# A change to a kernel

A Trainium2 kernel in raw Bass. Each change is traced through the code before it is run; then its result is given, and at the end why.

## The inputs

From the reference program:

~~~python
kernel_name = 'mk_perceiver_d4_seqx_r4_58e76d'
~~~

The reference program's inputs, by name, type and shape:

~~~text
x: float32 [8, 64, 256]
ctx_1024: float32 [8, 1601, 256]
mask_BxS2_bf1: bool [8, 1601]
mask_1x1xSxS2_fk1: float32 [1, 1, 64, 1601]
mask_BxSxS2_ff0: float32 [8, 64, 1601]
L0_xattn_ln_x_g: float32 [256]
L0_xattn_ln_x_b: float32 [256]
L0_xattn_ln_l_g: float32 [256]
L0_xattn_ln_l_b: float32 [256]
L0_xattn_qn_g: float32 [64]
L0_xattn_kn_g: float32 [64]
L0_xattn_Wq: float32 [256, 1024]
L0_xattn_Wkv: float32 [256, 2048]
L0_xattn_Wout: float32 [1024, 256]
L0_xattn_bout: float32 [256]
L0_attn_Wq: float32 [256, 256]
L0_attn_bq: float32 [256]
L0_attn_Wk: float32 [256, 256]
L0_attn_bk: float32 [256]
L0_attn_Wv: float32 [256, 256]
L0_attn_bv: float32 [256]
L0_attn_Wo: float32 [256, 256]
L0_attn_bo: float32 [256]
L0_ffn_Wr: float32 [256, 8]
L0_ffn_br: float32 [8]
L0_ffn_W1: float32 [8, 256, 256]
L0_ffn_b1: float32 [8, 256]
L0_ffn_W2: float32 [8, 256, 256]
L0_ffn_b2: float32 [8, 256]
L1_xattn_wq: float32 [256, 256]
L1_xattn_bq: float32 [256]
L1_xattn_wk: float32 [256, 256]
L1_xattn_bk: float32 [256]
L1_xattn_wv: float32 [256, 256]
L1_xattn_bv: float32 [256]
L1_xattn_wo: float32 [256, 256]
L1_xattn_bo: float32 [256]
L1_attn_ln_g: float32 [256]
L1_attn_ln_b: float32 [256]
L1_attn_f_in_w: float32 [1024, 256]
L1_attn_f_conv_w: float32 [512, 4]
L1_attn_f_conv_b: float32 [512]
L1_attn_f_xproj_w: float32 [96, 512]
L1_attn_f_dt_w: float32 [512, 64]
L1_attn_f_dt_b: float32 [512]
L1_attn_f_Alog: float32 [512, 16]
L1_attn_f_D: float32 [512]
L1_attn_f_out_w: float32 [256, 512]
L1_attn_b_in_w: float32 [1024, 256]
L1_attn_b_conv_w: float32 [512, 4]
L1_attn_b_conv_b: float32 [512]
L1_attn_b_xproj_w: float32 [96, 512]
L1_attn_b_dt_w: float32 [512, 64]
L1_attn_b_dt_b: float32 [512]
L1_attn_b_Alog: float32 [512, 16]
L1_attn_b_D: float32 [512]
L1_attn_b_out_w: float32 [256, 512]
L1_ffn_gate_w: float32 [8, 256]
L1_ffn_gate_b: float32 [8]
L1_ffn_w1: float32 [8, 256, 1024]
L1_ffn_b1: float32 [8, 1024]
L1_ffn_w3: float32 [8, 256, 1024]
L1_ffn_b3: float32 [8, 1024]
L1_ffn_w2: float32 [8, 512, 256]
L1_ffn_b2: float32 [8, 256]
L1_ffn_sw1: float32 [256, 1024]
L1_ffn_sb1: float32 [1024]
L1_ffn_sw3: float32 [256, 1024]
L1_ffn_sb3: float32 [1024]
L1_ffn_sw2: float32 [512, 256]
L1_ffn_sb2: float32 [256]
L2_xattn_Wq: float32 [256, 256]
L2_xattn_Wk: float32 [256, 256]
L2_xattn_Wv: float32 [256, 256]
L2_attn_in_proj_w: float32 [512, 256]
L2_attn_conv_w: float32 [256, 4]
L2_attn_conv_b: float32 [256]
L2_attn_x_proj_w: float32 [33, 256]
L2_attn_A_log: float32 [256, 16]
L2_attn_D_param: float32 [256]
L2_attn_out_proj_w: float32 [256, 256]
L2_ffn_Wr: float32 [256, 8]
L2_ffn_br: float32 [8]
L2_ffn_W1: float32 [8, 256, 1024]
L2_ffn_b1: float32 [8, 1024]
L2_ffn_W2: float32 [8, 1024, 256]
L2_ffn_b2: float32 [8, 256]
L3_xattn_Wq: float32 [256, 256]
L3_xattn_bq: float32 [256]
L3_xattn_Wk: float32 [256, 256]
L3_xattn_bk: float32 [256]
L3_xattn_Wv: float32 [256, 256]
L3_xattn_bv: float32 [256]
L3_xattn_Wp: float32 [256, 256]
L3_xattn_bp: float32 [256]
L3_attn_Wq: float32 [256, 256]
L3_attn_Wk: float32 [256, 64]
L3_attn_Wv: float32 [256, 64]
L3_attn_Wo: float32 [256, 256]
L3_ffn_W_qkv: float32 [256, 768]
L3_ffn_b_qkv: float32 [768]
L3_ffn_W_gate: float32 [256, 8]
L3_ffn_b_gate: float32 [8]
L3_ffn_W_experts: float32 [8, 256, 256]
L3_ffn_b_experts: float32 [8, 256]
~~~

## The kernel

This version passes the check below. Parts that the changes do not touch are left out, as marked.

~~~python
from contextlib import ExitStack, contextmanager
import numpy as np
import concourse.bass as bass
from concourse import mybir
P = 128
B, S, D = 8, 64, 256
N = B * S
NT = N // P
KT = D // P
CTX = 1601
CT = -(-CTX // P)
CLAST = CTX - (CT - 1) * P
# ... lines 13 to 49 left out
def turn(nc, out, tile, ident, carries_wait):
    if carries_wait:
        return nc.tensor.matmul(out, tile, ident, start=True, stop=True)
    return nc.tensor.transpose(out, tile, ident)
def take_wait(L, n=0):
    L.nc.vector.memset(L.unused[:, n:n + 1], 0.0)
class Layer:
    def __init__(self, nc, ctx, aps):
        self.nc, self.aps = nc, aps
        def sb(name, shape, dt=F32):
            return ctx.enter_context(nc.sbuf_tensor(name, shape, dt))
# ... lines 61 to 70 left out
        self.ident = self.const[:, C_IDENT:C_IDENT + P]
# ... lines 72 to 77 left out
        def sem(n):
            return ctx.enter_context(nc.semaphore(n))
# ... lines 80 to 122 left out
def psum4(nc, ctx, name):
    def pb(n, shape):
        return ctx.enter_context(nc.psum_tensor(name + n, shape, F32))
    return pb("wide", [P, 4, 512]), pb("bank4", [P, 512]), pb("bank5", [P, 512]), pb("bank67", [P, 2, 512])
def norm_vector(L, dve, chain, ln_stats_ready, rstd_ready, z_ready, x=None, z=None, nx=0):
# ... lines 128 to 142 left out
def norm_scalar(L, act, ln_stats_ready, rstd_ready, nx=0):
# ... lines 144 to 150 left out
def keep_busy(L, bank, n, cols=512):
    for _ in range(n):
        L.nc.tensor.matmul(bank[:, 0:cols], L.ident, L.const[:, 0:cols], start=True, stop=True)
def turn_tensor(L, pe, wide, zT_turned, z_ready=None, seen=0, z=None):
    nc = L.nc
    z = z or L.z
    for h in range(2):
        if z_ready is not None:
            pe.wait_ge(z_ready, seen + h + 1)
        for k in range(KT):
            for t in (2 * h, 2 * h + 1):
                c = k * 2 * P + (t % 2) * P
                last = nc.tensor.transpose(wide[:, h, c:c + P], z[:, t, k * P:(k + 1) * P], L.ident)
# ... lines 164 to 166 left out
def self_attention(L, nc, name, w, off, scale, bias_cols, mask, turn_out, w_ready):
    with ExitStack() as ctx:
        def sb(n, shape, dt=F32):
            return ctx.enter_context(nc.sbuf_tensor(name + n, shape, dt))
# ... lines 171 to 176 left out
        wq, wk, wv, wo = (w[:, o:o + KT * D].rearrange("p (k n) -> p k n", k=KT) for o in off)
        bq, bk, bv, bo = bias_cols or (None, None, None, None)
        qd = sb("q_of_head", [P, KT, B, 2, S])
# ... lines 180 to 206 left out
        turned = sem("probs_turned")
# ... lines 208 to 221 left out
        with nc.Block() as block:
# ... lines 223 to 305 left out
            def _(act):
# ... lines 307 to 330 left out
                def copy_turned(t):
                    act.wait_ge(turned, t + 1)
# ... lines 333 to 357 left out
            def _(pe):
# ... lines 359 to 363 left out
                for t in range(NT):
                    for k in range(KT):
                        last = nc.tensor.matmul(ps[:, 2 + t // 2, (t % 2) * D:(t % 2 + 1) * D],
                                                L.zT[:, k, t * P:(t + 1) * P], wv[:, k, :],
# ... lines 368 to 385 left out
                def turn_probs(t):
                    pe.wait_ge(probs_ready, t + 1)
                    for n in range(8):
                        last = nc.tensor.transpose(ps[:, 2 * t + n // 4, (n % 4) * P:(n % 4 + 1) * P],
                                                   sc[t][:, 2 * n:2 * n + 2, :].rearrange("p b s -> p (b s)"), L.ident)
                    last.then_inc(turned, 1)
# ... lines 392 to 402 left out
                def project(t):
                    pe.wait_ge(att_ready, KT * t + KT)
                    for k in range(KT):
                        att = aT[:, k, t * P:(t + 1) * P]
                        if turn_out:
                            last = nc.tensor.transpose(ps[:, 2 * t, k * P:(k + 1) * P], att, L.ident)
# ... lines 409 to 437 left out
def attention_and_experts(L, nc, w, w_ready, at):
    name, scale = "L3_ffn_", HD ** -0.5
    with ExitStack() as ctx:
        def sb(n, shape, dt=F32):
            return ctx.enter_context(nc.sbuf_tensor(name + n, shape, dt))
# ... lines 443 to 448 left out
        wq, wk, wv = (w[:, at[n]:at[n] + KT * D].rearrange("p (k n) -> p k n", k=KT) for n in ("Wq", "Wk", "Wv"))
# ... lines 450 to 458 left out
        T = (g3("logits"), g3("exp"), g3("probs"), sb("gate_max", [P, NT]), sb("gate_sum", [P, NT]), g3("top"),
             g3("top_index", U32), g3("top_index_f"), g3("chosen"), comb)
        combT = sb("combineT", [E, NT, P])
        qd = sb("q_of_head", [P, KT, B, 2, S])
# ... lines 463 to 489 left out
        turned = sem("probs_turned")
# ... lines 491 to 517 left out
        with nc.Block() as block:
# ... lines 519 to 609 left out
            def _(act):
# ... lines 611 to 628 left out
                def copy_turned(t):
                    act.wait_ge(turned, t + 1)
# ... lines 631 to 669 left out
            def _(pe):
# ... lines 671 to 680 left out
                for t in range(NT):
                    for k in range(KT):
                        last = nc.tensor.matmul(ps[:, 2 + t // 2, (t % 2) * D:(t % 2 + 1) * D],
                                                L.zT[:, k, t * P:(t + 1) * P], wv[:, k, :],
# ... lines 685 to 711 left out
                def turn_probs(t):
# ... lines 713 to 715 left out
                    for n in range(8):
                        b = 2 * (t % 2) + n // 4
                        last = nc.tensor.transpose(ps[:, b, (n % 4) * P:(n % 4 + 1) * P],
                                                   sc[t][:, 2 * n:2 * n + 2, :].rearrange("p b s -> p (b s)"), L.ident)
                    last.then_inc(turned, 1)
# ... lines 721 to 731 left out
                def project(t):
# ... lines 733 to 735 left out
                    for k in range(KT):
                        last = nc.tensor.matmul(out[:, k * P:(k + 1) * P], aT[:, k, t * P:(t + 1) * P], L.ident,
# ... lines 738 to 741 left out
                for t in range(NT):
                    last = nc.tensor.transpose(ps[0:E, 1, t * P:(t + 1) * P], comb[:, t, :], L.ident)
# ... lines 744 to 786 left out
def l2_xattn(L, nc, w, w_ready, at):
    name = "L2_xattn_"
    PAIRS = B // 2
    RING = 3
    FEAT = 4
    GROUPS = [(0, 4), (4, 4), (8, 4), (12, 1)]
    with ExitStack() as ctx:
        sems = []
        def sb(n, shape, dt=F32):
            return ctx.enter_context(nc.sbuf_tensor(name + n, shape, dt))
# ... lines 797 to 801 left out
        wq, wk, wv = (w[:, at[n]:at[n] + KT * D].rearrange("p (k n) -> p k n", k=KT) for n in ("Wq", "Wk", "Wv"))
# ... lines 803 to 837 left out
        with nc.Block() as block:
# ... lines 839 to 911 left out
            def _(act):
# ... lines 913 to 926 left out
                def copy_turned(u):
                    for g, (a, n) in enumerate(GROUPS):
                        r = tile_rows(a)
                        act.wait_ge(probs_turned, len(GROUPS) * u + g + 1)
# ... lines 931 to 940 left out
            def _(pe):
# ... lines 942 to 946 left out
                for n, (wt, src, bank) in enumerate(((wq, L.zT, 2), (wk, qT, 0))):
                    pe.wait_ge(q_ready, 2 * n)
                    for m in range(KT):
                        for k in range(KT):
                            last = nc.tensor.matmul(ps[:, bank + m, :], wt[:, k, m * P:(m + 1) * P],
# ... lines 952 to 968 left out
                def turn_weights(u):
                    pe.wait_ge(exp_ready, u + 1)
                    for g, (a, n) in enumerate(GROUPS):
                        if g >= 2:
                            pe.wait_ge(pT_ready, len(GROUPS) * u + g - 1)
                        for t in range(a, a + n):
                            r = tile_rows(t)
                            last = nc.tensor.transpose(ps[0:r, 4 + g % 2, (t - a) * P:(t - a + 1) * P],
                                                       sc[u % 2][:, t * P:t * P + r], L.ident)
                        last.then_inc(probs_turned, 1)
                def mix(u):
# ... lines 980 to 984 left out
                    for t in range(CT):
                        r = tile_rows(t)
                        pe.wait_ge(pT_ready, len(GROUPS) * u + t // 4 + 1)
# ... lines 988 to 993 left out
                def turn_mixed(u):
# ... lines 995 to 997 left out
                    for k in range(KT):
                        last = nc.tensor.transpose(ps[:, 7, k * P:(k + 1) * P], om[:, k * P:(k + 1) * P], L.ident)
                    last.then_inc(om_turned, 1)
                for u in range(PAIRS):
                    scores(u)
                    keep_busy(L, ps[:, 4, :], 4)
                    turn_weights(u)
# ... lines 1005 to 1007 left out
                for t in range(NT):
                    for k in range(KT):
                        last = nc.tensor.matmul(ps[:, t // 2, (t % 2) * D:(t % 2 + 1) * D],
                                                oT[:, k, t * P:(t + 1) * P], wv[:, k, :],
# ... lines 1012 to 1014 left out
def l0_xattn(L, nc, w, w_ready, at):
    name = "L0_xattn_"
    INNER, DH = 1024, 64
    KC = CTX + S
    TILES, HALF_T = 13, 7
    FIRST = HALF_T * P
    SCORES = FIRST + 1
    SECOND = KC - SCORES
    HALF = 833
    QK = 417
    KP = 4 * QK
    NEAR = CTX - (TILES - 1) * P
    NQ = INNER // P
    STEPS = B * NQ
# ... lines 1029 to 1036 stand in the diff
        sems = []
        def sb(n, shape, dt=F32):
            return ctx.enter_context(nc.sbuf_tensor(name + n, shape, dt))
        def sem(n):
            s = ctx.enter_context(nc.semaphore(name + n))
            sems.append(s)
            return s
        wide, bS, bO, bT = psum4(nc, ctx, name)
        wq, wk, wv = (w[:, at[n]:at[n] + KT * INNER].rearrange("p (k n) -> p k n", k=KT) for n in ("Wq", "Wk", "Wv"))
# ... lines 1046 to 1062 left out
        own_rows = nc.dram_tensor(name + "own_rows", (B, D), F32, kind="Internal").ap()
        sc2 = sb("scores", [P, 2, SCORES + 1])
        sc = sc2[:, :, :].rearrange("p a n -> p (a n)")
        pT = sb("probsT", [P, 2, HALF_T, 2, S])
# ... lines 1067 to 1124 left out
        turned = sem("probs_turned")
        pT_even = sem("probsT_even_ready")
        pT_odd = sem("probsT_odd_ready")
# ... lines 1128 to 1137 left out
        def key_place(t):
            return t * P if t < HALF_T else t * P + 1
# ... lines 1140 to 1145 left out
        with nc.Block() as block:
            @block.sync
            def _(sp):
# ... lines 1149 to 1188 left out
                def spread_scale(s):
# ... lines 1190 to 1192 left out
                    for h in range(2):
                        sp.dma_start(spread[h * DH:(h + 1) * DH, :, :].rearrange("p j n -> p (j n)"),
                                     k_scale_rows[s % 2, h:h + 1, :].broadcast_to([DH, KP])).then_inc(k_scale_moved, 16)
# ... lines 1196 to 1205 left out
                for s in range(STEPS):
                    b, p = divmod(s, NQ)
                    spread_scale(s)
                    if p == 1 and 1 <= b < B - 1:
# ... lines 1210 to 1212 left out
                    if p == 2 and b < B - 1:
                        load_feat(b + 1)
                    if p == 4 and b < B - 1:
                        spread_norms(b + 1)
            @block.vector
            def _(dve):
                chain = Chain(dve, dve_chain)
                def ctx_stats(b, tiles):
                    if tiles[0] == 0:
# ... lines 1222 to 1224 left out
                    for t in tiles:
# ... lines 1226 to 1229 left out
                    for t in tiles:
                        r = rows(t)
                        last = nc.vector.bn_aggr(mv[0:r, t, :], st[0:r, t, :])
                    for a, c in CTX_PIECES:
                        if tiles[-1] == c - 1:
                            chain(last)
                            nc.vector.tensor_scalar(ve[:, a:c], ve[:, a:c], EPS, None, ALU.add).then_inc(ctx_var_ready, 1)
                def ctx_norm(b, tiles):
                    piece = tiles[-1] // HALF_T
                    dve.wait_ge(ctx_rstd_ready, 4 * b + 2 * piece + 2)
                    for t in tiles:
# ... lines 1241 to 1243 left out
                    if tiles[-1] == CTX_PIECES[piece][1] - 1:
# ... lines 1245 to 1253 left out
                chain(nc.vector.tensor_scalar(gq[:, :], w[:, at["qn_g"]:at["qn_g"] + 1], DH ** -0.5,
# ... lines 1255 to 1274 left out
                for p in range(NQ):
                    bank = (bS, bO)[p % 2]
# ... lines 1277 to 1280 left out
                    nc.vector.tensor_scalar(half, bank[:, :], 1e-16, None, ALU.max).then_inc(q_clamped, 1)
# ... lines 1282 to 1288 left out
                def keys_turned(b, k, x):
# ... lines 1290 to 1296 left out
                    nc.vector.tensor_copy(xnT[b % 2][:, k, a:a + n * P], bT[:, 1, 0:n * P]).then_inc(xT_dve, 1)
# ... lines 1298 to 1309 left out
                def score_max(s):
# ... lines 1311 to 1313 left out
                    for h in range(2):
                        dve.wait_ge(scored, s + 1)
                        take_wait(L, h)
                        ps = wide[:, 2 * h:2 * h + 2, :].rearrange("p a n -> p (a n)")[:, 0:SCORES]
                        nc.vector.tensor_tensor_reduce(sc2[:, h, 0:SCORES], ps, mrow[b % 2][:, 1 - h:1 - h + SCORES], 1.0, -3.0e38,
                                                       ALU.add, ALU.max, mx[:, h:h + 1]).then_inc(s_taken, 1)
                def shift(s):
                    dve.wait_ge(swapped, s + 1)
# ... lines 1322 to 1332 stand in the diff
                    nc.vector.tensor_copy(pT[:, :, a:a + n, h, :],
                                          bT[:, 1, 0:n * P].rearrange("p (a c q) -> p c a q", c=2, q=S)
                                          ).then_inc(pT_odd, 1)
                def norms_turned(b):
                    dve.wait_ge(norm_turned, b)
                    if b >= 2:
                        dve.wait_ge(norm_stored, 32 * (b - 1))
                    nc.vector.tensor_copy(norm_cols[:, :], bT[0:2 * TILES, 1, 384:384 + P]).then_inc(norm_cols_ready, 1)
# ... lines 1341 to 1349 left out
                def keep_result(s):
                    b, p = divmod(s, NQ)
                    dve.wait_ge(v_applied, s + 1)
                    nc.vector.tensor_copy(qT[:, p, b * S:(b + 1) * S], bO[:, 256:256 + S]).then_inc(att_ready, 1)
# ... lines 1354 to 1356 left out
                def between(s, place):
                    b, p = divmod(s, NQ)
                    if b + 1 < B:
                        if (p, place) in stats_at:
                            ctx_stats(b + 1, stats_at[p, place])
                        for tiles in norm_at.get((p, place), ()):
                            ctx_norm(b + 1, tiles)
# ... lines 1364 to 1369 left out
                for s in range(STEPS + 2):
# ... lines 1371 to 1373 left out
                    between(s, 0)
                    if ahead:
                        key_copy(s + 1, 0)
                    if behind:
                        weights_turned(s - 1, 1)
                    between(s, 1)
# ... lines 1380 to 1386 stand in the diff
                        key_clamp(s + 1)
                    between(s, 2)
                    if s < STEPS:
                        score_max(s)
                    if s >= 2:
                        keep_result(s - 2)
# ... lines 1393 to 1404 left out
            def _(pool):
                def gains(b, n):
                    pool.wait_ge(ctx_normed, 2 * b + n + 1)
                    parts = [(0, HALF_T, P)] if n == 0 else [(HALF_T, TILES - 1, P), (TILES - 1, TILES, NEAR)]
# ... lines 1409 to 1439 left out
                for b in range(B):
# ... lines 1441 to 1449 left out
            def _(act):
# ... lines 1451 to 1478 left out
                def keys_turned(b, k, x):
# ... lines 1480 to 1483 left out
                    nc.scalar.activation(xnT[b % 2][:, k, a:a + n * P], bT[:, 0, 0:n * P], ACT.Copy).then_inc(xT_act, 1)
# ... lines 1485 to 1497 left out
                        nc.scalar.dma_start(k_scale_rows[s % 2, h].rearrange("(j n) -> j n", n=QK), rk[h:P:32, :]
                                            ).then_inc(k_scale_stored, 16)
                def exponentials(s):
                    act.wait_ge(shifted, s + 1)
                    for h in range(2):
# ... lines 1503 to 1512 stand in the diff
                    nc.scalar.activation(ohT[:, :, :], bO[:, 0:KT * P].rearrange("p (k n) -> p k n", n=P),
                                         ACT.Copy).then_inc(ohT_ready, 1)
                def keys_gained(b, k):
                    act.wait_ge(feat_scaled, 2 * (b - 1) + k + 1)
                    x = xnT[b % 2][:, k, 0:CTX + 1]
# ... lines 1518 to 1531 left out
                for s in range(STEPS + 2):
                    b, p = divmod(s, NQ)
                    ahead = s + 1 < STEPS
                    behind = 1 <= s <= STEPS
                    if b + 1 < B and p == 2:
                        ctx_rstd(b + 1, 0)
                    if behind:
                        weights_turned(s - 1, 0)
                    if ahead:
# ... lines 1541 to 1546 stand in the diff
                        mixed_turned(s - 2)
                    if ahead:
                        key_rnorm(s + 1)
                    if b + 1 < B and p == 2:
                        ctx_rstd(b + 1, 1)
                    if b + 1 < B and p == 6:
# ... lines 1553 to 1558 left out
            def _(pe):
# ... lines 1560 to 1570 left out
                def mean_q(p):
# ... lines 1572 to 1574 left out
                    nc.tensor.matmul((bS, bO)[p % 2][:, :], blk, sq[:, (p % 2) * N:(p % 2 + 1) * N], start=True, stop=True
# ... lines 1576 to 1582 left out
                def turn_keys(b, k, g):
# ... lines 1584 to 1592 left out
                    for i in range(n):
                        last = nc.tensor.transpose(bT[:, g % 2, i * P:(i + 1) * P], xn[b % 2][:, a + i, k * P:(k + 1) * P],
                                                   L.ident)
# ... lines 1596 to 1618 left out
                def scores(s):
# ... lines 1620 to 1625 left out
                    for e in range(2):
                        for h in range(2):
                            head = slice(h * DH, (h + 1) * DH)
                            for c in range(2):
                                lo, hi, shift = SCORE_COLS[h][c]
                                a, z = max(lo, 512 * e), min(hi, 512 * (e + 1))
                                last = nc.tensor.matmul(wide[c * S:(c + 1) * S, 2 * h + e, a - 512 * e:z - 512 * e],
                                                        qT[head, p, b * S:(b + 1) * S],
# ... lines 1634 to 1652 stand in the diff
                    nc.tensor.transpose(bT[0:2 * TILES, 1, 384:384 + P], mv[:, :, :].rearrange("p t i -> p (t i)"),
                                        L.ident).then_inc(norm_turned, 1)
                def swap_max(s):
                    pe.wait_ge(s_taken, 2 * s + 2)
                    if s >= 2:
                        pe.wait_ge(att_ready, s - 1)
                    nc.tensor.matmul(bO[:, 320:322], L.const[:, C_SWAP:C_SWAP + P], mx[:, :], start=True, stop=True
                                     ).then_inc(swapped, 1)
                def mix(s, tiles):
                    b = s // NQ
                    if tiles[0] == 0:
# ... lines 1664 to 1677 stand in the diff
                        last.then_inc(mixed, 1)
                def turn_mixed(s):
                    pe.wait_ge(oh_ready, s + 1)
                    pe.wait_ge(shifted, min(s + 2, STEPS))
                    for k in range(KT):
                        last = nc.tensor.transpose(bO[:, k * P:(k + 1) * P], oh[:, k * P:(k + 1) * P], L.ident)
                    last.then_inc(oh_turned, 1)
# ... lines 1685 to 1694 stand in the diff
                    for g in range(4):
                        turn_keys(0, k, g)
                for h in range(2):
                    keys(0, h)
                means(0)
                for s in range(STEPS + 2):
# ... lines 1701 to 1704 left out
                        keys(s + 1, 0)
                    if behind:
                        turn_weights(s - 1, 0)
                        turn_weights(s - 1, 1)
                    if ahead:
                        keys(s + 1, 1)
# ... lines 1711 to 1728 stand in the diff
                        swap_max(s)
                    if behind:
                        mix(s - 1, range(11, TILES))
                pe.wait_ge(att_ready, STEPS)
                for t in range(NT):
# ... lines 1734 to 1739 left out
def l1_xattn(L, nc, w, w_ready, at):
    name = "L1_xattn_"
    QUADS = B * KT
# ... lines 1743 to 1748 left out
    with ExitStack() as ctx:
        sems = []
        def sb(n, shape, dt=F32):
            return ctx.enter_context(nc.sbuf_tensor(name + n, shape, dt))
# ... lines 1753 to 1757 left out
        wq, wk, wv, wo = (w[:, at[n]:at[n] + KT * D].rearrange("p (k n) -> p k n", k=KT)
                          for n in ("wq", "wk", "wv", "wo"))
# ... lines 1760 to 1763 left out
        qd = sb("q_of_head", [P, KT, B, 2, S])
# ... lines 1765 to 1797 left out
        turned = sem("probs_turned")
# ... lines 1799 to 1807 left out
        def units_of(s):
# ... lines 1809 to 1811 left out
            return range((b + 1) * UNITS, (b + 1) * UNITS + KU) if b + 1 < B else range(0)
# ... lines 1813 to 1815 left out
        with nc.Block() as block:
            @block.sync
            def _(sp):
                for b in range(B):
# ... lines 1820 to 1828 left out
            def _(dve):
# ... lines 1830 to 1844 left out
                def unit_taken(i):
                    b, u, bank = unit(i)
                    dve.wait_ge(unit_projected, i + 1)
                    if u < KU:
                        m, c = divmod(u, len(CHUNKS))
                        a, n = CHUNKS[c]
                        nc.vector.tensor_scalar(kT[:, m, a:a + n], ps[:, bank, 0:n], w[:, at["bk"] + m:at["bk"] + m + 1],
                                                None, ALU.add).then_inc(unit_ready, 1)
                    else:
# ... lines 1854 to 1856 left out
                        nc.vector.tensor_copy(V[0:r, 2 * v:2 * v + n, :],
                                              ps[0:r, bank, 0:n * D].rearrange("p (a n) -> p a n", n=D)).then_inc(unit_ready, 1)
# ... lines 1859 to 1868 left out
                def inverse_sums(s):
# ... lines 1870 to 1873 left out
                    for j in range(4):
                        last = nc.vector.tensor_scalar(rdiag[:, j, :], L.ident, rs[:, j:j + 1], None, ALU.mult)
# ... lines 1876 to 1909 left out
            def _(act):
# ... lines 1911 to 1919 left out
                def weights_turned(s):
                    for n, t in enumerate(TILE_ORDER):
                        i = CT * s + n
                        r = tile_rows(t)
                        act.wait_ge(turned, i + 1)
                        if i >= RING:
                            act.wait_ge(weighed, i - RING + 1)
                        nc.scalar.activation(pT[0:r, i % RING, :, :], ps[0:r, 6 + n % 2, :].rearrange("p (a n) -> p a n", n=P),
                                             ACT.Copy).then_inc(pT_ready, 1)
# ... lines 1929 to 1935 left out
                for s in range(QUADS + 1):
                    if s >= 1:
                        weights_turned(s - 1)
# ... lines 1939 to 1941 left out
            def _(pe):
# ... lines 1943 to 1952 left out
                def project_unit(i):
                    b, u, bank = unit(i)
# ... lines 1955 to 1958 left out
                    if u < KU:
                        m, c = divmod(u, len(CHUNKS))
                        a, n = CHUNKS[c]
                        for k in range(KT):
                            last = nc.tensor.matmul(ps[:, bank, 0:n], wk[:, k, m * P:(m + 1) * P],
                                                    cT[b % 2][:, k, a:a + n], start=(k == 0), stop=(k == KT - 1))
                    else:
                        for t in range(2 * (u - KU), min(2 * (u - KU) + 2, CT)):
                            r = tile_rows(t)
                            for k in range(KT):
                                last = nc.tensor.matmul(ps[0:r, bank, (t % 2) * D:(t % 2 + 1) * D],
                                                        cT[b % 2][:, k, t * P:t * P + r], wv[:, k, :],
# ... lines 1971 to 1983 left out
                def turn_weights(s, n):
                    i = CT * s + n
                    t = TILE_ORDER[n]
                    r = tile_rows(t)
                    if n == 0:
                        pe.wait_ge(exp_ready, 4 * s + 4)
                        pe.wait_ge(unit_ready, units_before(s) + len(units_of(s)))
                    if n >= 2:
                        pe.wait_ge(pT_ready, i - 1)
                    for j in range(4):
                        last = nc.tensor.transpose(ps[0:r, 6 + n % 2, j * P:(j + 1) * P], sc[:, j, t * P:t * P + r], L.ident)
                    last.then_inc(turned, 1)
# ... lines 1996 to 2020 left out
                for s in range(QUADS + 1):
                    n = 0
                    for i, (after, c) in enumerate(CHUNK_ORDER):
                        while s >= 1 and n <= after:
                            turn_weights(s - 1, n)
# ... lines 2026 to 2046 left out
def l3_xattn(L, nc, w, w_ready, at):
    name = "L3_xattn_"
    G16 = D // HD
    GROUPS = [(0, 4, P), (4, 4, P), (8, 4, P), (12, 1, CLAST)]
    NG = len(GROUPS)
    ALL = B * NG
    LAG = 3
    with ExitStack() as ctx:
        sems = []
        def sb(n, shape, dt=F32):
            return ctx.enter_context(nc.sbuf_tensor(name + n, shape, dt))
# ... lines 2058 to 2062 left out
        wq, wk, wv, wp = (w[:, at[n]:at[n] + KT * D].rearrange("p (k n) -> p k n", k=KT)
# ... lines 2064 to 2112 left out
        def group_psum(i):
            a, n, r = GROUPS[i % NG]
            return ps[0:r, 2 * (i % 2):2 * (i % 2) + 2, :].rearrange("p a (b n) -> p (a b) n", n=D)[:, 0:n, :]
        def group_keys(i):
            a, n, r = GROUPS[i % NG]
# ... lines 2118 to 2120 left out
        def per_head(tile, i):
            a, n, r = GROUPS[i % NG]
# ... lines 2123 to 2125 left out
        with nc.Block() as block:
            @block.sync
            def _(sp):
                for b in range(B):
# ... lines 2130 to 2142 left out
            def _(dve):
# ... lines 2144 to 2161 left out
                def keys_taken(i):
                    a, n, r = GROUPS[i % NG]
# ... lines 2164 to 2224 left out
            def _(pool):
                for i in range(ALL + 1):
                    if i < ALL:
                        a, n, r = GROUPS[i % NG]
# ... lines 2229 to 2231 left out
                    if i >= 1:
                        a, n, r = GROUPS[(i - 1) % NG]
# ... lines 2234 to 2260 left out
            def _(pe):
# ... lines 2262 to 2272 left out
                def keys(i):
                    b, g = divmod(i, NG)
                    a, n, r = GROUPS[g]
# ... lines 2276 to 2286 left out
                def sums(i):
                    b, g = divmod(i, NG)
                    a, n, r = GROUPS[g]
# ... lines 2290 to 2300 left out
                def turn_sums(b):
                    pe.wait_ge(kg_ready, KT * b + KT)
                    for f in range(KT):
                        for m in range(KT):
                            last = nc.tensor.transpose(ps[:, 6, f * D + m * P:f * D + (m + 1) * P],
                                                       kg[:, m, f * P:(f + 1) * P], L.ident)
                    last.then_inc(G_turned, 1)
                def project_v(b):
# ... lines 2309 to 2311 left out
                    for m in range(KT):
                        for f in range(KT):
                            last = nc.tensor.matmul(ps[:, 7, m * P:(m + 1) * P], GT[:, f, m * P:(m + 1) * P],
                                                    wv[:, f, m * P:(m + 1) * P], start=(f == 0), stop=(f == KT - 1))
# ... lines 2316 to 2324 left out
                for i in range(ALL + LAG + 3):
                    if i < ALL:
                        keys(i)
                    if i == 2:
                        pe.wait_ge(q_ready, 1)
                        for k in range(KT):
                            for t in range(NT):
                                last = nc.tensor.transpose(ps[:, 6 + k, t * P:(t + 1) * P], q[:, t, k * P:(k + 1) * P], L.ident)
# ... lines 2333 to 2345 left out
                pe.wait_ge(oT_ready, B)
# ... lines 2347 to 2355 left out
def mamba(L, nc, name, w, at, w_ready, DI, R, b_row, turns, twice):
# ... lines 2357 to 2362 left out
    HB = 2 * B
# ... lines 2364 to 2372 left out
    with ExitStack() as ctx:
        sems = []
        def sb(n, shape, dt=F32):
            return ctx.enter_context(nc.sbuf_tensor(name + n, shape, dt))
# ... lines 2377 to 2380 left out
        banks = ctx.enter_context(nc.psum_tensor(name + "banks", [P, 8, 512], F32))
# ... lines 2382 to 2438 left out
        with nc.Block() as block:
# ... lines 2440 to 2455 left out
            def _(dve):
# ... lines 2457 to 2467 left out
                for part in range(2):
                    dve.wait_ge(zT_turned, part + 1)
                    half = slice(part * N // 2, (part + 1) * N // 2)
                    if twice:
                        for k in range(KT):
                            g, b = at["ln_g"] + k, at["ln_b"] + k
                            last = nc.vector.tensor_scalar(L.zT[:, k, half], banks[:, part, k * 2 * P:(k + 1) * 2 * P],
                                                           w[:, g:g + 1], w[:, b:b + 1], ALU.mult, ALU.add)
                    else:
                        last = nc.vector.tensor_copy(L.zT[:, :, half], turned_half(banks, part))
                    last.then_inc(zT_ready, 1)
                if twice:
                    for k in range(KT):
                        g, b = at["ln_g"] + k, at["ln_b"] + k
                        turned = banks[:, 0:2, k * 2 * P:(k + 1) * 2 * P].rearrange("p h (b s) -> p h b s", s=S)
                        nc.vector.tensor_scalar(zT2[:, k, :].rearrange("p (h b s) -> p h b s", h=2, s=S),
                                                turned[:, :, :, ::-1],
# ... lines 2485 to 2510 left out
                def steps(d):
                    for q in range(PC):
                        dve.wait_ge(dt_logs_ready, d * PC + q + 1)
                        ps = banks[:, DT_BANK[d][q]:DT_BANK[d][q] + 2, :]
                        part = dt[d][:, 2 * q:2 * q + 2, :]
                        chain(nc.vector.scalar_tensor_tensor(part, ps, 0.0, part, ALU.max, ALU.add))
                        dve.wait_ge(u_ready, d * MT + 2 * q + 2)
                        nc.vector.tensor_tensor(du[d][:, 2 * q:2 * q + 2, :], part, u[d][:, 2 * q:2 * q + 2, :],
# ... lines 2519 to 2554 left out
            def _(act):
# ... lines 2556 to 2563 left out
                for d, pre in enumerate(turns):
# ... lines 2565 to 2579 left out
                    for q in range(PC):
                        act.wait_ge(dt_projected, d * PC + q + 1)
                        part = dt[d][:, 2 * q:2 * q + 2, :]
                        base = 2 * (d * PC + q)
                        nc.scalar.activation(part, banks[:, DT_BANK[d][q]:DT_BANK[d][q] + 2, :], ACT.Abs
                                             ).then_inc(act_chain, 1)
                        act.wait_ge(act_chain, base + 1)
                        nc.scalar.activation(part, part, ACT.Exp, scale=-1.0).then_inc(act_chain, 1)
                        act.wait_ge(act_chain, base + 2)
                        nc.scalar.activation(part, part, ACT.Ln, bias=1.0).then_inc(dt_logs_ready, 1)
                def turn_out(d):
                    for i, bank in enumerate(DU_BANK[d]):
                        act.wait_ge(du_turned, d * MT + i + 1)
                        per = NT // MT
                        nc.scalar.activation(duT[d][:, i * per:(i + 1) * per, :].rearrange("p t n -> p (t n)"),
                                             banks[:, bank, :], ACT.Copy).then_inc(duT_ready, 1)
                def diagonal(g):
# ... lines 2597 to 2599 left out
                    for t in range(NT):
                        last = nc.scalar.activation(diag[:, g % DIAG_RING, t, :], L.ident, ACT.Copy,
# ... lines 2602 to 2645 left out
            def _(pe):
# ... lines 2647 to 2688 left out
                def turn_steps(d):
                    pe.wait_ge(du_ready, (d + 1) * PC)
                    per = NT // MT
                    for i, bank in enumerate(DU_BANK[d]):
                        for t in range(i * per, (i + 1) * per):
                            for m in range(MT):
                                c = (t - i * per) * MT * P + m * P
                                last = nc.tensor.transpose(banks[:, bank, c:c + P], du[d][:, m, t * P:(t + 1) * P],
                                                           L.ident)
# ... lines 2698 to 2809 left out
        last = nc.vector.max(mx8[:, t, :], sel[:, t, :])
    chain(last)
    for t in range(NT):
        last = nc.vector.max_index(ix8[:, t, :], mx8[:, t, :], sel[:, t, :])
# ... lines 2814 to 2827 left out
TILES = 15
def route_vector(L, nc, dve, chain, T, logit_ps, counts_ps, w, at, kind, sems):
    lg, ex, pr, m4, r4, mx8, ix8, ixf, choice, chosen, comb, gates, thr, tiles, ends, base, pos_f, pos, ended, own_f, own = T
# ... lines 2831 to 2851 left out
        last = nc.vector.max(mx8[:, t, :], sel[:, t, :])
    chain(last)
    for t in range(NT):
        last = nc.vector.max_index(ix8[:, t, :], mx8[:, t, :], sel[:, t, :])
# ... lines 2856 to 2858 left out
        last = nc.vector.tensor_tensor(choice[:, c, :, :], iota, b8(ixf[:, :, c]), ALU.is_equal)
# ... lines 2860 to 2875 left out
    chain(nc.vector.tensor_reduce(tiles[:, :], thr[:, :, :], AX.X, ALU.add))
    one = w[:, at["one"]:at["one"] + E]
    chain(nc.vector.tensor_tensor_scan(ends[:, :], one, tiles[:, :], 0.0, ALU.mult, ALU.add))
# ... lines 2879 to 2882 left out
        last = nc.vector.tensor_tensor(gates[:, c, :, :], choice[:, c, :, :], base[:, :, :], ALU.mult)
# ... lines 2884 to 2892 left out
        last = nc.vector.tensor_tensor(gates[:, c, :, :], choice[:, c, :, :], comb[:, :, :], ALU.mult)
    chain(last)
    chain(nc.vector.tensor_reduce(pos_f[:, :, :], gates[:, :, :, :], AX.X, ALU.add))
def routed_experts(L, nc, name, w, at, w_ready, kind, src, F, swiglu, shared):
# ... lines 2897 to 2899 left out
    use, L.routed_layers = L.routed_layers, L.routed_layers + 1
    with ExitStack() as ctx:
        sems = []
        def sb(n, shape, dt=F32):
            return ctx.enter_context(nc.sbuf_tensor(name + n, shape, dt))
# ... lines 2905 to 2918 left out
        T = (g3("logits"), g3("exp"), g3("probs"), sb("max", [P, NT]), sb("rsum", [P, NT]), g3("top"),
# ... lines 2920 to 2986 left out
        first = ps[:, 4:6, :].rearrange("p a (b n) -> p (a b) n", n=D)
# ... lines 2988 to 2999 left out
        with nc.Block() as block:
# ... lines 3001 to 3056 left out
            def _(dve):
# ... lines 3058 to 3116 left out
                nc.vector.tensor_tensor(L.x[:, :, :], L.x[:, :, :], first, ALU.add).then_inc(first_added, 1)
# ... lines 3118 to 3196 left out
            def _(pe):
# ... lines 3198 to 3249 left out
                def turned(j):
# ... lines 3251 to 3256 left out
                def up(j, g):
# ... lines 3258 to 3265 left out
                    for a in range(2 if swiglu else 1):
                        bank = (a_bank(j, g), b_bank(g))[a]
# ... lines 3268 to 3315 left out
def slot_experts(L, nc, name, w, at, w_ready, src):
# ... lines 3317 to 3320 left out
    with ExitStack() as ctx:
        sems = []
        def sb(n, shape, dt=F32):
            return ctx.enter_context(nc.sbuf_tensor(name + n, shape, dt))
# ... lines 3325 to 3554 left out
        k.add(n, KT, lambda i, n=n: _col(i["L0_attn_" + n]))
# ... lines 3556 to 3616 left out
        k.add(name, KT, lambda i, n=n: _col(i["L3_ffn_b_qkv"][n * D:(n + 1) * D]))
# ... lines 3618 to 3654 left out
        k.add(n, KT, lambda i, n=n: _col(i["L1_xattn_" + n]))
# ... lines 3656 to 3664 left out
        k.add(n, KT, lambda i, n=n: _col(i["L1_attn_" + n]))
# ... lines 3666 to 3718 left out
        L = Layer(nc, ctx, aps)
# ... lines 3720 to 3753 left out
    for name, make, _ in LAYERS:
# ... lines 3755 to 3770 left out
~~~

## The check

Each version is built for the chip and then run in the instruction-level simulator with its race detector on. The run must end, and the outputs must be finite and agree with the reference within bounds. A version can fail by a data race, a semaphore race, a deadlock, NaN or inf, wrong values, a read of memory that it has not written, or a refusal by the build. The simulator fills memory that was never written with NaN and refuses most reads of bytes that still belong to an earlier tile.

## Change 1, to the kernel above

~~~diff
--- before.py
+++ after.py
@@ -1029,8 +1029,8 @@
     SPAN = [(0, HALF), (HALF, KC - HALF)]
     SCORE_COLS = [[(0, SCORES, 0), (0, SECOND, SCORES)], [(1, SCORES, -1), (0, SECOND + 1, FIRST)]]
     KEY_GROUPS = [(0, 4), (4, 3), (7, 4), (11, 2)]
-    GROUPS = [(0, 0, 4), (0, 4, 3), (1, 0, 4), (1, 4, 3)]
-    MIX_ORDER = [(c, a) for part in (range(4), range(4, HALF_T)) for c in range(2) for a in part
+    GROUPS = [(0, 0, 4, 0), (0, 4, 3, 1), (1, 0, 2, 0), (1, 2, 2, 0), (1, 4, 3, 1)]
+    MIX_ORDER = [(c, a) for part in (range(2), range(2, 4), range(4, HALF_T)) for c in range(2) for a in part
                  if c * HALF_T + a < TILES]
     CTX_PIECES = [(0, HALF_T), (HALF_T, TILES)]
     with ExitStack() as ctx:
@@ -1322,11 +1322,11 @@
                     nc.vector.scalar_tensor_tensor(nm[:, :], mx[:, :], -1.0, bO[:, 320:322], ALU.mult, ALU.min
                                                    ).then_inc(shifted, 1)
                 def weights_turned(s, g):
-                    h, a, n = GROUPS[g]
+                    h, a, n, _ = GROUPS[g]
                     b, p = divmod(s, NQ)
-                    if g == 3 and p == 3 and b + 1 < B:
+                    if g == 4 and p == 3 and b + 1 < B:
                         norms_turned(b + 1)
-                    dve.wait_ge(turned, 4 * s + g + 1)
+                    dve.wait_ge(turned, 5 * s + g + 1)
                     half = slice(h * S, (h + 1) * S)
                     last = (1 - h) * FIRST
                     nc.vector.tensor_copy(px[half, s % 2:s % 2 + 1], sc2[half, h, last:last + 1])
@@ -1380,7 +1380,7 @@
                     if ahead:
                         key_copy(s + 1, 1)
                     if behind:
-                        weights_turned(s - 1, 3)
+                        weights_turned(s - 1, 4)
                     if s < STEPS:
                         keys_normed(s)
                     if ahead:
@@ -1503,10 +1503,10 @@
                         nc.scalar.activation(sc2[:, h, 0:SCORES], sc2[:, h, 0:SCORES], ACT.Exp, bias=nm[:, h:h + 1]
                                              ).then_inc(exp_ready, 1)
                 def weights_turned(s, g):
-                    h, a, n = GROUPS[g]
-                    act.wait_ge(turned, 4 * s + g + 1)
+                    h, a, n, _ = GROUPS[g]
+                    act.wait_ge(turned, 5 * s + g + 1)
                     nc.scalar.activation(pT[:, :, a:a + n, h, :],
-                                         bT[:, 0, 0:n * P].rearrange("p (a c q) -> p c a q", c=2, q=S),
+                                         bT[:, 0, a * P:(a + n) * P].rearrange("p (a c q) -> p c a q", c=2, q=S),
                                          ACT.Copy).then_inc(pT_even, 1)
                 def mixed_turned(s):
                     act.wait_ge(oh_turned, s + 1)
@@ -1541,6 +1541,7 @@
                         key_square(s + 1, 0)
                     if behind:
                         weights_turned(s - 1, 2)
+                        weights_turned(s - 1, 3)
                     if ahead:
                         key_square(s + 1, 1)
                     if s >= 2:
@@ -1634,19 +1635,21 @@
                                                         kn[head, s % 2, a + shift:z + shift], start=True, stop=True)
                     last.then_inc(scored, 1)
                 def turn_weights(s, g):
-                    h, a, n = GROUPS[g]
+                    h, a, n, bank = GROUPS[g]
                     b, p = divmod(s, NQ)
-                    if a == 0:
+                    if g in (0, 2):
                         pe.wait_ge(exp_ready, 2 * s + h + 1)
                     if g == 2:
-                        pe.wait_ge(pT_even, 2 * s + 1)
-                    if g == 3:
+                        pe.wait_ge(pT_even, 3 * s + 1)
+                    if g == 4:
                         pe.wait_ge(pT_odd, 2 * s + 1)
-                    for t in range(a, a + n):
-                        last = nc.tensor.transpose(bT[:, g % 2, (t - a) * P:(t - a + 1) * P],
-                                                   sc2[:, h, h + t * P:h + (t + 1) * P], L.ident)
+                    first = a if bank == 0 else 0
+                    for t in range(n):
+                        c = (first + t) * P
+                        last = nc.tensor.transpose(bT[:, bank, c:c + P], sc2[:, h, h + (a + t) * P:h + (a + t + 1) * P],
+                                                   L.ident)
                     last.then_inc(turned, 1)
-                    if g == 3 and p == 3 and b + 1 < B:
+                    if g == 4 and p == 3 and b + 1 < B:
                         turn_norms(b + 1)
                 def turn_norms(b):
                     pe.wait_ge(ctx_rstd_ready, 4 * b + 4)
@@ -1664,14 +1667,15 @@
                         if s % NQ == 0:
                             pe.wait_ge(xn_ready, 3 * b + 3)
                             pe.wait_ge(latents_moved[b % 2], 32 * (b // 2) + 32)
-                        pe.wait_ge(pT_even, 2 * s + 2)
                         if s >= 1:
                             pe.wait_ge(oh_ready, s)
-                    if tiles[0] == 4:
-                        pe.wait_ge(pT_odd, 2 * s + 2)
                     for i in tiles:
                         c, a = MIX_ORDER[i]
                         t = c * HALF_T + a
+                        if i in (0, 4):
+                            pe.wait_ge(pT_even, 3 * s + 2 + i // 4)
+                        if i == 8:
+                            pe.wait_ge(pT_odd, 2 * s + 2)
                         last = nc.tensor.matmul(bS[:, 0:D + 1], pT[:, c, a, :, :].rearrange("p h q -> p (h q)"),
                                                 xn[b % 2][:, t, :], start=(i == 0), stop=(i == TILES - 1))
                     if tiles[-1] == TILES - 1:
@@ -1685,10 +1689,11 @@
                 def apply_v(s):
                     p = s % NQ
                     pe.wait_ge(ohT_ready, s + 1)
-                    for h in range(2):
-                        c = (2 * p + h) * DH
-                        for k in range(KT):
-                            last = nc.tensor.matmul(bO[h * DH:(h + 1) * DH, 256:256 + S], wv[:, k, c:c + DH],
+                    for k in range(KT):
+                        for j in range(4):
+                            c = 2 * p * DH + 32 * j
+                            h = j // 2
+                            last = nc.tensor.matmul(bO[32 * j:32 * (j + 1), 256:256 + S], wv[:, k, c:c + 32],
                                                     ohT[:, k, h * S:(h + 1) * S], start=(k == 0), stop=(k == KT - 1))
                     last.then_inc(v_applied, 1)
                 for k in range(KT):
@@ -1711,18 +1716,19 @@
                     if behind:
                         turn_weights(s - 1, 2)
                         turn_weights(s - 1, 3)
+                        turn_weights(s - 1, 4)
                     if s >= 2:
                         turn_mixed(s - 2)
                     if behind:
                         mix(s - 1, range(4))
                     if ahead:
                         means(s + 1)
+                    if s >= 2:
+                        apply_v(s - 2)
                     if behind:
                         mix(s - 1, range(4, 6))
                     if s < STEPS:
                         scores(s)
-                    if s >= 2:
-                        apply_v(s - 2)
                     if behind:
                         mix(s - 1, range(6, 11))
                     if s < STEPS:
~~~

### Trace

1. Hunks, in order.
- `GROUPS`: five entries with a bank field; head 1 tiles 0–3 split into g=2 (a=0, n=2, bank 0) and g=3 (a=2, n=2, bank 0). `MIX_ORDER` in three parts.
- Vector `weights_turned`: unpacks four fields, `turned` at `5 * s + g + 1`, `norms_turned` at g=4; reads `bT[:, 1]`.
- Vector loop: second call uses g=4.
- Scalar `weights_turned`: `turned` at `5 * s + g + 1`; reads `bT[:, 0, a * P:(a + n) * P]`.
- Scalar loop: adds `weights_turned(s - 1, 3)`; `pT_even` now rises 3 per step.
- `turn_weights`: bank from `GROUPS`, new column offset, waits on `exp_ready`, `pT_even`, `pT_odd`.
- `mix`: `pT_even` and `pT_odd` waits move inside the loop, at i=0, 4, 8.
- `apply_v`: four 32-partition outputs in `bO[:, 256:320]`, k outermost.
- Tensor loop: adds `turn_weights(s - 1, 4)`; `apply_v(s - 2)` moves ahead of `scores(s)`.

2. Counts of `turned`. TensorE increments once per group, five per step, so group g of step s gives 5s+g+1. ScalarE waits for g=0, 2, 3: values 1, 3, 4 at s=0, and 316, 318, 319 at s=63 (STEPS = 64, total 320). VectorE waits for g=1, 4: values 2, 5 at s=0, and 317, 320 at s=63. One producer; the Trainium skill, "PSUM — Partial Sum Buffer", states that matmuls start and complete in program order. The counts agree.

3. Counts of `pT_even` and `pT_odd`. ScalarE's copies of g=0, 2, 3 give 3s+1, 3s+2, 3s+3; VectorE's copies of g=1, 4 give 2s+1, 2s+2. `turn_weights` g=2 waits `pT_even >= 3 * s + 1`, the copy of g=0, before overwriting bank 0 of `bT`. g=4 waits `pT_odd >= 2 * s + 1`, the copy of g=1, before overwriting bank 1. Both reuse guards match the new numbering.

4. Columns and shapes. g=0: bank 0, columns 0:512. g=1: `first = 0`, bank 1, columns 0:384, read as `bT[:, 1, 0:n * P]`. g=2: bank 0, columns 0:256, from `sc2[:, 1, 1:257]`. g=3: `first = 2`, bank 0, columns 256:512, from `sc2[:, 1, 257:513]`. g=4: bank 1, columns 0:384, from `sc2[:, 1, 513:897]`; the row holds SCORES + 1 = 898 elements. ScalarE reads 0:512, 0:256, 256:512 for g=0, 2, 3, each written under `bT` by its group. g=3 has no `exp_ready` wait of its own, but follows g=2's wait for `2 * s + 2` on the same queue. Indices stay in range.

5. Bank 0 of `bT` between g=3's write and g=2's read. `bT` is `bank67`, shape `[P, 2, 512]` fp32, so `bT[:, 0, :]` is exactly one 2 KiB bank on all 128 partitions. Is TensorE's write of g=3 ordered against ScalarE's copy of g=2?
- TensorE, step s=0 (loop trip 1): `turn_weights(0, 2)` issues two transposes into columns 0:256, the last with `then_inc(turned, 1)`, giving 3.
- `turn_weights(0, 3)` follows directly. `g in (0, 2)` is false, `g == 2` false, `g == 4` false: no wait. It writes columns 256:512 of the same bank, partitions 0–127.
- ScalarE: `act.wait_ge(turned, 3)`, then the Copy reads `bT[:, 0, 0:256]`, partitions 0–127, and increments `pT_even` to 2.
- The value 3 releases ScalarE's read just as TensorE goes on to g=3's transposes. An order in one direction needs TensorE to see `pT_even >= 2` before g=3; the first such wait is in `mix` at i=0, issued later. An order in the other direction needs ScalarE to see `turned >= 4` before g=2's copy; that wait stands only before g=3's copy.

The bytes are disjoint, but the same PSUM page states that two engines on one bank and quadrant collide even at disjoint columns, with an error raised and readers mostly getting wrong data, and that guarding must go by bank and quadrant, not by address. In the earlier code `bT[:, g % 2]` alternated banks, so consecutive groups never shared one. The pair recurs at s=31 (`turned` 158, 159) and s=63 (318, 319). This is an unordered TensorE write and ScalarE read on one PSUM bank.

6. Waits in `mix`. New `MIX_ORDER`: i=0–3 are a=0,1 for c=0,1; i=4–7 are a=2,3; i=8–10 are (0,4..6); i=11–12 are (1,4), (1,5); (1,6) is dropped since 13 is not below TILES. Thirteen entries, as `stop=(i == TILES - 1)` expects. i=0 waits 3s+2, covering g=0 and g=2; i=4 waits 3s+3, covering g=3; i=8 waits `pT_odd >= 2 * s + 2`, covering g=1 and g=4. The removed waits are each replaced. Calls `range(4)`, `range(4, 6)`, `range(6, 11)`, `range(11, 13)` contain 0, 4 and 8. Every `pT` read has its writer's count ahead of it.

7. Next step's g=0 and g=1 overwrite both banks of `bT`. They come after `mix(s - 1)` on the TensorE queue, which waited for 3s+3 and 2s+2 of that step, so all five copies are finished. Waits of `turn_keys` on these banks are left out.

8. `apply_v`. Outputs start at partitions 0, 32, 64, 96, each one quadrant; weights `wv[:, k, c:c + 32]` with c = 128p + 32j, at most 896 + 96 + 32 = 1024 = INNER. j=0,1 use h=0 and j=2,3 use h=1, the same mapping as before. Four groups are open in one bank at once; the PSUM page states that a starting matmul clears bits only on the quadrants it writes, so k=1 accumulates correctly. Whether the builder accepts an output starting at partition 96 is not shown in the printed lines.

9. Moved `apply_v` and bank `bO`. It waits `ohT_ready >= s + 1`, so ScalarE's read of `bO[:, 0:256]` is done. `turn_mixed(s - 2)` ahead of it waited `shifted >= min(s, STEPS)` in loop terms, so `shift(s - 1)` has read `bO[:, 320:322]`. `swap_max(s - 1)` waited `att_ready >= s - 2`, covering `keep_result(s - 3)`. `swap_max(s)` still waits for `keep_result(s - 2)`. The bank stays guarded.

10. Deadlock from the move? ScalarE's `mixed_turned(s - 2)` needs `oh_turned` and, ahead of it, `turned` for g=3; both come from TensorE instructions issued before `apply_v(s - 2)`. The waits in `key_square` are left out. The printed waits form no cycle.

11. Weighing. Counts, indices, `mix` waits and `apply_v` values close on printed lines. The open fault is step 5: g=3's transposes into bank 0 of `bT` run with nothing ordering them against ScalarE's copy of g=2 from that bank, first on loop trip 1 and on every step after. The missing order follows from the waits alone, on any schedule. A build refusal over the partition-96 output would come earlier, but rests on unseen builder behaviour and ranks below. The forecast is a data race in the form of a PSUM bank conflict.

Verdict before the run: it fails with a data race (chance of passing: 12 in 100).

### Result

The version failed with a data race.

~~~text
PsumBankConflict: PSUM bank conflict (core 0): Activation READ(L0_xattn_bank67) and the earlier PE WRITE(L0_xattn_bank67) both use PSUM bank 6, partitions 0-31, and nothing orders them: the earlier instruction is PE instruction #110 and engine Activation is only synchronized with PE instructions through #108.
Prior Instruction I-5242 :  PE Matmult out=[dt.float32@L0_xattn_bank67_set+384:[[1024, 128], [1, 128]]] in=[dt.float32@const_set:[[2004, 128], [1, 128]], dt.float32@L0_xattn_scores_set+1283:[[1796, 128], [1, 128]]] start_tensor_calc=True stop_tensor_calc=True is_transpose=True tile_size=(128, 128) tile_position=(0, 0)  update:S[L0_xattn_probs_turned]++1
Current Instruction I-3539 : ACT Activation wait:S[L0_xattn_probs_turned]>=3 out=[dt.float32@L0_xattn_probsT_set+64:[[1792, 128], [896, 2], [128, 2], [1, 64]]] in=[dt.float32@L0_xattn_bank67_set:[[1024, 128], [64, 2], [128, 2], [1, 64]], 0, 1, 0] func=ActivationFunctionType.Copy  update:S[L0_xattn_probsT_even_ready]++1
~~~

## Trying a fix

Step 5 found this. PE #110 is the last g=3 transpose (column 384, scores offset 898 + 385 = 1283); Activation's wait `>=3` reaches only #108, the end of g=2. TensorE must wait for g=2's copy before g=3; delaying the copy instead would undo the split.

~~~diff
--- before.py
+++ after.py
@@ -1640,6 +1640,6 @@
                     if g in (0, 2):
                         pe.wait_ge(exp_ready, 2 * s + h + 1)
-                    if g == 2:
-                        pe.wait_ge(pT_even, 3 * s + 1)
+                    if g in (2, 3):
+                        pe.wait_ge(pT_even, 3 * s + g - 1)
                     if g == 4:
                         pe.wait_ge(pT_odd, 2 * s + 1)
~~~

For g=3 the wait is 3s+2, the count left by g=2's copy, so bank 0 is written only after that read. That copy needs `turned` at 5s+3, already issued, so the printed lines close no cycle. The copy of g=3 is covered by `mix` at i=4 before the next g=0. The remaining risk is another user of bank 0, likely in a left-out line such as `means`, and the simulator's handling of the partition-96 output. Chance of passing: 84 in 100.

The patched version passed the check.

The run confirms that the added wait closes the reported pair and that no second fault showed in the simulator; the patched version was not run on a chip. The patch cures the fault. It gives up the overlap of g=2's copy with g=3's transposes and with what TensorE issues behind them, g=4's transposes first. "would undo the split" goes too far: a delayed copy still leaves two groups. Issuing g=4, in bank 1, between them would not by itself order g=3 against g=2's copy; the wait would still be needed.

## Why change 1 failed

The rule comes from the Trainium skill, "PSUM — Partial Sum Buffer": two engines on one bank and 32-partition quadrant must be ordered, even at disjoint columns. Before the change, tiles 0–3 of head 1 were one group with one increment after its last transpose, `bT[:, g % 2]` put the next group (the old g=3, tiles 4–6) in the other bank, and `pe.wait_ge(pT_even, 2 * s + 1)` held bank 0 until its earlier copy was done.

A chip would be harmed too where the two accesses overlap in time, which nothing in the failing version prevents: by that page an overlap raises `PSUM_COLLISION` (status 1004) and the reader mostly gets wrong data (not run).

The trace in hindsight. Step 5 decided it, by the real cause, and at s=0, the place the message names.

The doubt of steps 8 and 11 is settled: the failing version was built and ran as far as the conflict, and the patched version passed, so the output at partition 96 is accepted. It was the only other fault named. The patched version keeps that `apply_v` and its earlier place, so steps 8 and 9 hold in the simulator. Steps 7 and 10 rested in part on left-out waits of `turn_keys` and `key_square`; the pass shows no race or deadlock there. The recurrence that step 5 gives for s=31 and s=63 was not seen, since the failing run stopped at its first conflict.

To carry over. When a group of TensorE writes into PSUM is split into smaller groups, each with its own increment, check which bank each piece lands in: a later piece written to a bank and quadrant that another engine is already released to access must be ordered with that access, by a wait on either side, or go to another bank or quadrant, even at disjoint columns.
